# A change to a kernel

A Trainium2 kernel in raw Bass. Each change is traced through the code before it is run; then its result is given, and at the end why.

## The inputs

From the reference program:

~~~python
kernel_name = 'mk_early_fusion_d2_tok_img1024_r4_8a9f63'
~~~

The reference program's inputs, by name, type and shape:

~~~text
x: float32 [32, 3, 96, 96]
txt: float32 [32, 32, 256]
L0_tok_W: float32 [256, 768]
L0_tok_b: float32 [256]
L0_attn_Wq: float32 [256, 256]
L0_attn_bq: float32 [256]
L0_attn_Wk: float32 [256, 256]
L0_attn_bk: float32 [256]
L0_attn_Wv: float32 [256, 256]
L0_attn_bv: float32 [256]
L0_attn_Wo: float32 [256, 256]
L0_attn_bo: float32 [256]
L0_ffn_router_w: float32 [64, 256]
L0_ffn_e_bias: float32 [64]
L0_ffn_Wg: float32 [64, 256, 128]
L0_ffn_Wu: float32 [64, 256, 128]
L0_ffn_Wd: float32 [64, 128, 256]
L0_ffn_SWg: float32 [256, 256]
L0_ffn_SWu: float32 [256, 256]
L0_ffn_SWd: float32 [256, 256]
L1_attn_W_A: float32 [16, 256]
L1_attn_W_V: float32 [256, 256]
L1_attn_W_O: float32 [256, 256]
L1_attn_b_O: float32 [256]
L1_ffn_W1: float32 [8, 256, 1024]
L1_ffn_b1: float32 [8, 1024]
L1_ffn_W2: float32 [8, 1024, 256]
L1_ffn_b2: float32 [8, 256]
L1_ffn_Wr: float32 [256, 8]
L1_ffn_br: float32 [8]
~~~

## The kernel

This version passes the check below. Parts that the changes do not touch are left out, as marked.

~~~python
import concourse.bass as bass
from concourse import mybir
from contextlib import ExitStack
import numpy as np
P = 128
D = 256
DC = D // P
B = 32
NPATCH = 36
NTXT = 32
S = NPATCH + NTXT
T = B * S
NT = T // P
PIN = 768
PC = PIN // P
H = 16
HD = D // H
HC = H // DC
# ... lines 19 to 24 left out
REPLACED = -3e38
# ... lines 26 to 29 left out
HALF = P // 2
# ... lines 31 to 51 left out
ABLK = 4
UNITS = ABLK * DC
# ... lines 54 to 66 left out
def constants():
# ... lines 68 to 98 left out
    at, cols = {}, 0
    for name, a in parts.items():
        at[name] = (cols, a.shape[0], a.shape[1])
# ... lines 102 to 107 left out
def early_fusion(nc, a, out, upto=99):
    ctx = ExitStack()
    with ctx:
        k = {}
        def sb(name, shape, dt=fp32, stack=ctx):
            return stack.enter_context(nc.sbuf_tensor(name, shape, dt))
# ... lines 114 to 116 left out
        _, at = constants()
        cst = sb("cst", [P, a["consts"].shape[1]])
        logit1 = sb("logit1", [P, NT, E1])
        late = dict(w_a=sb("late_w_a", [P, DC, H]), w_v=sb("late_w_v", [P, DC, D]), w_o=sb("late_w_o", [P, DC, D]),
# ... lines 121 to 128 left out
        k.update(out=out, stage_sems=[], h=h, xn=xn, xT=xT, cst=cst, sb=sb, logit1=logit1, late=late, attn=attn,
# ... lines 130 to 142 left out
def sems(nc, k, prefix, names):
    made = [nc.alloc_semaphore(f"{prefix}_{n}") for n in names.split()]
    k["stage_sems"] += made
    return made
def ring_sems(nc, k, name, n):
    return sems(nc, k, name, " ".join(str(i) for i in range(n)))
# ... lines 149 to 152 left out
def embed_and_norm(nc, a, k):
# ... lines 154 to 158 left out
    with ExitStack() as st:
        sb = lambda n, s, d=fp32: k["sb"](n, s, d, st)
# ... lines 161 to 170 left out
        (consts_in, bias_in, attn_in, txt_in, sums, moved, txt_placed, turned, placed, stated, measured, eps_set, rooted, inverted,
         normed, turned_back, turn_moved) = sems(
# ... lines 173 to 181 left out
        ident = k["const"]("ident")
        with nc.Block() as block:
            @block.sync
            def _(sp):
# ... lines 186 to 198 left out
                sp.dma_start(attn["bo"][:, :], a["bo"].broadcast_to([P, D])).then_inc(attn_in, 16)
            @block.scalar
            def _(act):
# ... lines 202 to 207 left out
                def move_sums(i):
                    for m in range(DC):
                        n = i * DC + m
                        act.wait_ge(sums, n + 1)
                        nc.scalar.activation(
                            hT[:, m, i * EBLK:(i + 1) * EBLK, 0:NPATCH],
                            ps[:, n % 2, 0:COLS].rearrange("p (b s) -> p b s", s=NPATCH),
                            ACT.Identity, bias=bias[:, m:m + 1]).then_inc(moved, 1)
# ... lines 216 to 219 left out
                def move_turned(i):
                    for t in range(*BATCHES[i]):
                        act.wait_ge(turned_back, t + 1)
                        nc.scalar.activation(xT[:, :, t * P:(t + 1) * P],
                                             pn[:, t % 3, 0:D].rearrange("p (c n) -> p c n", c=DC),
                                             ACT.Copy).then_inc(turn_moved, 1)
# ... lines 226 to 240 left out
            def _(pe):
                def sum_patches(i):
                    if i:
                        pe.wait_ge(patches_in[i], 16)
                    for m in range(DC):
# ... lines 246 to 254 left out
                        mm.then_inc(sums, 1)
                def turn(i):
                    pe.wait_ge(moved, (i + 1) * DC)
                    for t in range(*BATCHES[i]):
                        if t >= 3:
                            pe.wait_ge(placed, t - 2)
                        for c in range(DC):
                            mm = nc.tensor.transpose(pt[:, t % 3, c * P:(c + 1) * P],
                                                     hflat[:, c, t * P:(t + 1) * P], ident)
                        mm.then_inc(turned, 1)
                def turn_back(i):
                    for t in range(*BATCHES[i]):
                        pe.wait_ge(normed, t + 1)
                        if t >= 3:
                            pe.wait_ge(turn_moved, t - 2)
                        for c in range(DC):
                            mm = nc.tensor.transpose(pn[:, t % 3, c * P:(c + 1) * P],
                                                     xn[:, t, c * P:(c + 1) * P], ident)
# ... lines 273 to 283 left out
            def _(dve):
                for i in range(NB):
                    lo, hi = BATCHES[i]
                    for n in range(lo, hi + 2):
                        if n < hi:
                            dve.wait_ge(turned, n + 1)
                            nc.vector.tensor_copy(h[:, n, :], pt[:, n % 3, 0:D]).then_inc(placed, 1)
                        if lo <= n - 1 < hi:
                            dve.wait_ge(placed, n)
                            nc.vector.bn_stats(stats[:, n - 1, :], h[:, n - 1, :]).then_inc(stated, 1)
                        if lo <= n - 2 < hi:
                            dve.wait_ge(stated, n - 1)
                            nc.vector.bn_aggr(mv[:, n - 2, :], stats[:, n - 2, :]).then_inc(measured, 1)
                    dve.wait_ge(rooted, i + 1)
                    nc.vector.reciprocal(rstd[:, lo:hi], std[:, lo:hi]).then_inc(inverted, 1)
                    dve.wait_ge(measured, hi)
                    dve.wait_ge(inverted, i + 1)
                    for t in range(lo, hi):
                        nc.vector.tensor_scalar(xn[:, t, :], h[:, t, :], mv[:, t, 0:1], rstd[:, t:t + 1],
                                                ALU.subtract, ALU.mult).then_inc(normed, 1)
def window_attention(nc, a, k, m, aT, wo):
    h, xT = k["h"], k["xT"]
# ... lines 306 to 317 stand in the diff
        w_in = k["attn_in"]
        xb = sb("xb", [P, DC, CB])
# ... lines 320 to 341 stand in the diff
        first_jobs, mid_jobs = list(enumerate(JOBS)), list(enumerate(JOBS))
        last_jobs = list(enumerate(JOBS[:-2])) + [None, None]
        n_first, n_mid = len(JOBS), len(JOBS)
        PRO = 2
        def job_count(blk, n):
            return PRO + n if isinstance(blk, int) and blk == 0 else PRO + n_first + (blk - 1) * n_mid + n
        def blocks(eng, body):
            body(0, first_jobs)
            with eng.Fori(1, NBLK - 1, 1) as blk:
                body(blk, mid_jobs)
            body(NBLK - 1, last_jobs)
        with nc.Block() as block:
            @block.sync
            def _(sp):
                sp.dma_start(wo[:, :, :], a["wo"]).then_inc(m["routing_in"], 16)
                sp.dma_start(m["router"][:, :, :], a["router"]).then_inc(m["routing_in"], 16)
                sp.dma_start(m["e_bias"][:, :], a["e_bias"].broadcast_to([P, E0])).then_inc(m["routing_in"], 16)
                sp.dma_start(m["up"][:, :, :], a["shared_up"]).then_inc(m["routing_in"], 16)
                sp.dma_start(m["down"][:, :, :], a["shared_down"]).then_inc(m["routing_in"], 16)
            @block.gpsimd
            def _(pool):
                nc.gpsimd.tensor_copy(xb[:, :, :], xT[:, :, 0:CB]).then_inc(block_copied, 1)
                head_of = k["const"]("head_of").unsqueeze(2).broadcast_to([P, PER, S])
                pool.wait_ge(w_in, 112)
                def shift(unit, slot4, slot2):
                    pool.wait_ge(peaked, unit + 1)
                    nc.gpsimd.tensor_tensor(probs[:, slot4, :, :], probs[:, slot4, :, :],
                                            peak[:, slot2, :].unsqueeze(2).broadcast_to([S, HC, S]),
                                            ALU.subtract).then_inc(shifted, 1)
                def body(blk, table):
                    for step in range(UNITS):
                        c, b = step // ABLK, step % ABLK
                        if c == 0:
                            if isinstance(blk, int) and blk == 0:
                                pool.wait_ge(jobs_moved, PRO)
                            else:
                                pool.wait_ge(jobs_moved, job_count(blk, 0))
                        else:
                            pool.wait_ge(jobs_moved, job_count(blk, JOBS.index(("k1", 1)) + 1))
                        if not (isinstance(blk, int) and blk == 0 and step < 2):
                            pool.wait_ge(scored, blk * UNITS + step - 1)
                        nc.gpsimd.tensor_tensor(
                            kheads[:, step % 2, :, :],
                            kT[:, c, b * S:(b + 1) * S].unsqueeze(1).broadcast_to([P, PER, S]),
                            head_of, ALU.mult).then_inc(keys_spread, 1)
                        if not (isinstance(blk, int) and blk == 0 and step == 0):
                            shift(blk * UNITS + step - 1, (step - 1) % 4, (step - 1) % 2)
                        if step == 6 and table is not last_jobs:
                            pool.wait_ge(jobs_done, job_count(blk, JOBS.index(("v", 3)) + 1))
                            nc.gpsimd.tensor_copy(xb[:, :, :], xT[:, :, bass.ds((blk + 1) * CB, CB)])\
                                .then_inc(block_copied, 1)
                blocks(pool, body)
                shift(NBLK * UNITS - 1, 3, 1)
            @block.tensor
            def _(pe):
                def project(w, m, cols):
                    for c in range(DC):
                        mm = nc.tensor.matmul(pjob[:, 0:CB], w[:, c, m * P:(m + 1) * P], cols(c),
# ... lines 400 to 402 left out
                project(wq, 0, lambda c: xT[:, c, 0:CB])
                pe.wait_ge(jobs_moved, 1)
                project(wk, 0, lambda c: xT[:, c, 0:CB])
                def do_job(blk, n, job):
                    kind, which = job
                    pe.wait_ge(jobs_moved, job_count(blk, n))
                    if kind == "v":
                        if which == 0:
                            pe.wait_ge(block_copied, blk + 1)
                        for c in range(DC):
                            mm = nc.tensor.matmul(pjob[0:S, 0:D], xb[:, c, which * S:(which + 1) * S], wv[:, c, :],
                                                  start=(c == 0), stop=(c == DC - 1))
                        mm.then_inc(jobs_done, 1)
                    else:
                        ahead = 0 if which else 1
                        project(wq if kind[0] == "q" else wk, which,
                                lambda c: xT[:, c, bass.ds((blk + ahead) * CB, CB)])
                def turn(unit, slot4, slot2, first):
                    pe.wait_ge(exped, unit + 1)
                    if not first:
                        pe.wait_ge(turn_moved, unit)
                    for hd in range(HC):
                        mm = nc.tensor.transpose(pturn[0:S, hd // 4, (hd % 4) * S:(hd % 4 + 1) * S],
                                                 probs[:, slot4, hd, :], ident[0:S, 0:S])
                    mm.then_inc(turned, 1)
                def weigh(unit, slot2, img, c, first):
# ... lines 429 to 444 stand in the diff
                        c, b = step // ABLK, step % ABLK
                        if step == 0:
                            pe.wait_ge(jobs_moved, job_count(blk, 0))
                        pe.wait_ge(keys_spread, blk * UNITS + step + 1)
                        if not (start and step < 1):
                            pe.wait_ge(masked, blk * UNITS + step)
                        if step == 4:
                            pe.wait_ge(jobs_moved, job_count(blk, JOBS.index(("q1", 1)) + 1))
                        for g in range(STRIPS):
                            strip = slice(g * STRIP, (g + 1) * STRIP)
                            mm = nc.tensor.matmul(pscore[0:S, g, 0:PER * S], qT[strip, c, b * S:(b + 1) * S],
                                                  kheads[strip, step % 2, :, :].rearrange("p m n -> p (m n)"),
                                                  start=True, stop=True)
                        mm.then_inc(scored, 1)
# ... lines 459 to 464 stand in the diff
                            v = (step - 3) % UNITS
# ... lines 466 to 487 stand in the diff
                    for step in range(UNITS):
                        unit = blk * UNITS + step
                        scores = pscore[0:S, :, 0:PER * S].rearrange("q g (m n) -> q g m n", n=S)
                        dve.wait_ge(scored, unit + 1)
                        if not (start and step < 4):
                            dve.wait_ge(turned, unit - 3)
                        if not (start and step < 2):
                            dve.wait_ge(shifted, unit - 1)
                        nc.vector.tensor_tensor(probs[:, step % 4, :, :].rearrange("q (g m) n -> q g m n", m=PER), scores,
                                                k["const"]("mask").unsqueeze(1).unsqueeze(1)
                                                .broadcast_to([S, STRIPS, PER, S]), ALU.add).then_inc(masked, 1)
                        dve.wait_ge(masked, unit + 1)
                        nc.vector.tensor_reduce(peak[:, step % 2, :], probs[:, step % 4, :, :], AX.X, ALU.max)\
                            .then_inc(peaked, 1)
                        if not (start and step < 3):
                            normalise(unit - 3, (step - 3) % 2, start and step < 5)
# ... lines 504 to 513 stand in the diff
                    normalise(NBLK * UNITS + step - 3, (step - 3) % 2)
            @block.scalar
            def _(act):
                scale = float(HD) ** -0.5
                def move_job(blk, n, job):
                    kind, which = job
                    act.wait_ge(jobs_done, job_count(blk, n + 1))
# ... lines 521 to 530 stand in the diff
                        nc.scalar.activation(dst[:, which, :], pjob[:, 0:CB], ACT.Identity,
                                             bias=bias[:, which:which + 1]).then_inc(jobs_moved, 1)
                def place_out(blk, step):
# ... lines 534 to 541 stand in the diff
                    nc.scalar.activation(probs[:, slot, :, :], probs[:, slot, :, :], ACT.Exp, scale=scale)\
                        .then_inc(exped, 1)
                def move_turned(unit, slot):
                    act.wait_ge(turned, unit + 1)
                    nc.scalar.activation(four(probsT[:, slot, :, :]),
                                         pturn[0:S, :, 0:4 * S].rearrange("q g (m n) -> q g m n", n=S),
                                         ACT.Copy).then_inc(turn_moved, 1)
                act.wait_ge(w_in, 112)
                act.wait_ge(jobs_done, 1)
                nc.scalar.activation(qT[:, 0, :], pjob[:, 0:CB], ACT.Identity, bias=bq[:, 0:1]).then_inc(jobs_moved, 1)
                act.wait_ge(jobs_done, 2)
                nc.scalar.activation(kT[:, 0, :], pjob[:, 0:CB], ACT.Identity, bias=bk[:, 0:1]).then_inc(jobs_moved, 1)
                def body(blk, table):
                    start = isinstance(blk, int) and blk == 0
                    for step in range(UNITS):
                        unit = blk * UNITS + step
                        if not (start and step < 1):
                            exp(unit - 1, (step - 1) % 4)
                        if table[step]:
                            move_job(blk, *table[step])
                        if not (start and step < 2):
                            move_turned(unit - 2, step % 2)
                        if not (start and step < 4):
                            place_out(blk, step)
                blocks(act, body)
                n_units = NBLK * UNITS
                for step in range(4):
                    place_out(NBLK, step)
                    if step < 1:
                        exp(n_units - 1, 3)
                    if step < 2:
                        move_turned(n_units + step - 2, step % 2)
def places(k, st, name, E, K, n_slots):
    sb = lambda n, s, d=fp32: k["sb"](f"{name}_{n}", s, d, st)
    return dict(
        E=E, K=K, n_slots=n_slots, token="token" if K == K0 else "token_1",
        chosen=sb("chosen", [P, NT, E]),
        chosen_b=sb("chosen_b", [P, NT, E], bf16),
        before_b=sb("before_b", [P, P], bf16),
        ones_b=sb("ones_b", [P, P], bf16),
        iota_h=sb("iota_h", [P, SLOTS0], fp16),
        rank=sb("rank", [P, NT, E]),
        sums_b=sb("sums_b", [P, 3, E], bf16),
        tiles=sb("tiles", [P, E]), tiles_i=sb("tiles_i", [P, E], i32),
        zeros=sb("zeros", [P, E]), ends=sb("ends", [P, E]), base=sb("base", [P, E]),
        rest=sb("rest", [P, E]), half_ends=sb("half_ends", [P, E]), limit=sb("limit", [P, E]), shift=sb("shift", [P, E]),
        first_pair=sb("first_pair", [P, 1]), full_below=sb("full_below", [P, 2]), half_below=sb("half_below", [P, 2]),
        slot8=sb("slot8", [P, NT, 8]),
        slot=sb("slot", [P, NT, K]), slot_i=sb("slot_i", [P, NT, K], i32),
        hi_i=sb("hi_i", [P, NT, K], i32), lo_i=sb("lo_i", [P, NT, K], i32),
        hi_pair=sb("hi_pair", [P, NT, K, 2], fp16), lo_pair=sb("lo_pair", [P, NT, K, 2], fp16),
        below=sb("below", [P, E]), tile_expert=sb("tile_expert", [P, 2]),
    )
def count_places_1(nc, dve, link, r, prank, ptotal, ranks_ready, totals_ready):
# ... lines 596 to 598 left out
    link(nc.vector.tensor_tensor_scan(upto[:, :], r["carry"][:, :], ptotal, 0.0, ALU.mult, ALU.add))
    by_expert = upto[:, :].rearrange("p (e t) -> p e t", t=NT)
    by_tile = upto[:, :].rearrange("p (e t) -> p t e", t=NT)
    total = by_expert[:, :, NT - 1]
    vs = nc.vector.tensor_scalar
    every = lambda x: x[:, :].unsqueeze(1).broadcast_to([P, NT, E1])
# ... lines 605 to 607 left out
    vs(r["rest"][:, :], r["tiles"][:, :], float(P), None, ALU.mult)
    link(nc.vector.tensor_tensor_scan(r["ends"][:, :], r["tiles"][:, :], r["zeros"][:, :], 0.0, ALU.add, ALU.add))
    vs(r["limit"][:, :], r["ends"][:, :], float(P), None, ALU.mult)
# ... lines 611 to 613 left out
    vs(r["base"][:, :], r["base"][:, :], float(P), None, ALU.mult)
    link(nc.vector.tensor_tensor_scan(r["half_ends"][:, :], r["rest"][:, :], r["zeros"][:, :], 0.0, ALU.add, ALU.add))
    link(vt(r["shift"][:, :], r["half_ends"][:, :], r["rest"][:, :], ALU.subtract))
    link(nc.vector.scalar_tensor_tensor(r["shift"][:, :], r["shift"][:, :], 0.5, r["ends"][:, :], ALU.mult, ALU.subtract))
    link(vs(r["shift"][:, :], r["shift"][:, :], r["first_pair"][:, 0:1], float(P), ALU.add, ALU.mult))
    dve.wait_ge(ranks_ready, 1)
    link(vt(r["rank"][:, :, :], prank.rearrange("p (t e) -> p t e", e=E1), by_tile, ALU.add))
    link(vt(r["rank"][:, :, :], r["rank"][:, :, :], every(r["base"]), ALU.add))
    link(vt(r["moved"][:, :, :], r["rank"][:, :, :], every(r["limit"]), ALU.is_ge))
    link(vt(r["moved"][:, :, :], r["moved"][:, :, :], every(r["shift"]), ALU.mult))
    link(vt(r["rank"][:, :, :], r["rank"][:, :, :], r["moved"][:, :, :], ALU.add))
    link(vt(r["rank"][:, :, :], r["rank"][:, :, :], r["chosen"][:, :, :], ALU.mult))
    link(nc.vector.tensor_reduce(r["slot"][:, :, 0], r["rank"][:, :, :], AX.X, ALU.max))
# ... lines 627 to 643 left out
def one_hots_1(nc, dve, k, r, link, hot):
    vt = nc.vector.tensor_tensor
    iota = r["iota_h"]
    for lo, hi in HOT_PARTS:
# ... lines 648 to 652 left out
        vt(r["hi_hot"][:, lo:hi, :], r["hi_is"][:, lo:hi, :], wide(r["token_h"], SLOTS1), ALU.mult).then_inc(hot, 1)
# ... lines 654 to 660 left out
def count_places(nc, dve, link, r, pcount, ptotal, beyond, ranks_ready, totals_ready):
    E, K = r["E"], r["K"]
# ... lines 663 to 680 left out
    for t0, n, ap in banks(pcount, E):
        last = vt(r["rank"][:, t0:t0 + n, :], ap, wide(r["base"], n), ALU.add)
# ... lines 683 to 687 left out
    for t in range(NT):
        last = nc.vector.max(r["slot8"][:, t, :], r["rank"][:, t, :])
    link(last)
    link(nc.vector.tensor_scalar(r["slot_i"][:, :, :], r["slot8"][:, :, 0:K], 1.0, None, ALU.subtract))
    nc.vector.tensor_scalar(r["slot"][:, :, :], r["slot8"][:, :, 0:K], 1.0, None, ALU.subtract)
# ... lines 693 to 713 left out
        mm = nc.tensor.matmul(prow[:, q * P:(q + 1) * P], r["tile_expert"][:, q:q + 1], k["const"]("ident"),
                              start=True, stop=True)
# ... lines 716 to 722 left out
def attention_and_mixture_0(nc, a, k):
    with ExitStack() as st:
        sb = lambda n, s, d=fp32: k["sb"](f"m0_{n}", s, d, st)
# ... lines 726 to 732 left out
        with ExitStack() as js:
# ... lines 734 to 737 left out
            m["routing_in"], = sems(nc, k, "m0j", "routing_in")
            aT = jb("aT", [P, DC, T])
# ... lines 740 to 746 left out
def join_and_route(nc, k, m, r, aT, wo):
    h, xn, xT = k["h"], k["xn"], k["xT"]
    ident = k["const"]("ident")
# ... lines 750 to 754 left out
    with ExitStack() as rs:
# ... lines 756 to 759 left out
        biased = rb("biased", [P, NT, E0])
# ... lines 761 to 775 left out
        pup = rs.enter_context(nc.psum_tensor("m0_pup", [P, 2, 512], fp32))
        pdown = rs.enter_context(nc.psum_tensor("m0_pdown", [P, 2, 512], fp32))
        pcount = rs.enter_context(nc.psum_tensor("m0_pcount", [P, 3, 512], fp32))
        ptable = rs.enter_context(nc.psum_tensor("m0_ptable", [P, 512], fp32))
        pproj, pturn = pup, pdown
        prow = pcount[0:1, 2, 128:128 + 2 * P]
        (projected, added, stated, measured, eps_set, rooted, inverted, normed, turned, turn_moved, rows_out, logits, scored,
         chain, chosen_ready, summed, set_up, ranks, totals, hot, hot_used, tabled, experts_counted, row_turned, up_done,
         low_found, low_ready, up_moved, hid_ready, down_done, down_moved, shared_added, marked, weighed) = sems(
# ... lines 785 to 787 left out
        with nc.Block() as block:
# ... lines 789 to 795 left out
            def _(pool):
# ... lines 797 to 803 left out
                for t in range(SHARED_EARLY):
# ... lines 805 to 807 left out
                    nc.gpsimd.tensor_tensor(hid[:, t % 2, :], gate_act[:, t % 2, :], up_sb[:, t % 2, :],
                                            ALU.mult).then_inc(hid_ready, 1)
# ... lines 810 to 818 left out
                nc.gpsimd.tensor_tensor(coef[:, :, :], score[:, :, :], r["chosen"][:, :, :], ALU.mult).then_inc(weighed, 1)
            @block.scalar
            def _(act):
# ... lines 822 to 826 left out
                for n, (lo, hi) in enumerate(BATCHES):
                    act.wait_ge(measured, hi)
                    nc.scalar.activation(std[:, lo:hi], mv[:, lo:hi, 1], ACT.Sqrt, bias=eps[:, 0:1]).then_inc(rooted, 1)
                    for t in range(lo, hi):
                        act.wait_ge(turned, t + 1)
                        nc.scalar.activation(xT[:, :, t * P:(t + 1) * P],
                                             pturn[:, t % 2, 0:D].rearrange("p (c n) -> p c n", c=DC),
                                             ACT.Copy).then_inc(turn_moved, 1)
# ... lines 835 to 852 left out
            def _(pe):
# ... lines 854 to 860 left out
                def turn(t):
                    pe.wait_ge(normed, t + 1)
                    if t >= 2:
                        pe.wait_ge(turn_moved, t - 1)
# ... lines 865 to 867 left out
                def route(t):
                    pe.wait_ge(turn_moved, t + 1)
# ... lines 870 to 891 left out
                def counts_of_bank(bank):
                    for u in range(7):
                        t, n = bank * 8 + u, 7 - u
                        last = bank == 0 and u == 6
# ... lines 896 to 937 left out
            def _(dve):
# ... lines 939 to 947 left out
                def normalise(n):
                    lo, hi = BATCHES[n]
                    dve.wait_ge(rooted, n + 1)
                    nc.vector.reciprocal(rstd[:, lo:hi], std[:, lo:hi]).then_inc(inverted, 1)
                    dve.wait_ge(measured, hi)
                    dve.wait_ge(inverted, n + 1)
                    for t in range(lo, hi):
                        nc.vector.tensor_scalar(xn[:, t, :], h[:, t, :], mv[:, t, 0:1], rstd[:, t:t + 1],
                                                ALU.subtract, ALU.mult).then_inc(normed, 1)
# ... lines 957 to 1000 left out
                for t in range(NT):
                    last = nc.vector.max(best8[:, t, :], biased[:, t, :])
                link(last)
                for t in range(NT):
                    last = nc.vector.match_replace(r["rank"][:, t, :], best8[:, t, :], biased[:, t, :], REPLACED)
# ... lines 1006 to 1057 left out
def expert_tiles_0(nc, a, k, ids, tile_expert_row, x_rows, y_rows, r, coef, wt):
    ident = k["const"]("ident")
# ... lines 1060 to 1074 left out
    with ExitStack() as es:
        sb = lambda n, s, d=fp32: k["sb"](f"x0_{n}", s, d, es)
# ... lines 1077 to 1085 left out
        pturn = es.enter_context(nc.psum_tensor("x0_pturn", [P, 3, 512], fp32))
        pup = es.enter_context(nc.psum_tensor("x0_pup", [P, 3, 512], fp32))
        pdown = es.enter_context(nc.psum_tensor("x0_pdown", [P, 2, 512], fp32))
        (indexed, gathers, turned, turn_moved, up_done, gated, hid_ready, down_done, down_moved, late_in, weighed) = sems(
# ... lines 1090 to 1093 left out
        with nc.Block() as block:
# ... lines 1095 to 1101 left out
            def _(sp):
# ... lines 1103 to 1111 left out
                late = k["late"]
                for name in ("w_a", "w_v", "w_o", "wr"):
                    sp.dma_start(late[name][:, :, :], a[name]).then_inc(late_in, 16)
                sp.dma_start(late["b_o"][:, :], a["b_o"].broadcast_to([P, D])).then_inc(late_in, 16)
                sp.dma_start(late["br"][:, :], a["br"].broadcast_to([P, E1])).then_inc(late_in, 16)
# ... lines 1117 to 1125 left out
            def _(pool):
                def take_ids(n, s):
                    nc.gpsimd.tensor_copy(idx[:, s:s + 1], ids[:, bass.ds(column(n, s), 1)]).then_inc(indexed, 1)
                def body(first, n, _):
                    for s in range(R):
                        ahead, at = (n, s + 1) if s + 1 < R else (n + 1, 0)
                        if not (isinstance(ahead, int) and ahead == ROUNDS):
                            if not first or s + 1 == R:
                                pool.wait_ge(x_in[at], ahead * 16)
                            take_ids(ahead, at)
                        if not first or s >= LEAD:
                            pool.wait_ge(turn_moved, n * R + s - LEAD + 1)
# ... lines 1138 to 1145 left out
            def _(pe):
# ... lines 1147 to 1151 left out
                def up(j, s, rnd, bank):
# ... lines 1153 to 1156 left out
                    pe.wait_ge(turn_moved, j + 1)
                    for side, (lane, _) in enumerate(sides):
                        for m in range(2):
                            for c in range(DC):
                                at = c * P + side * wide
                                for rows in range(0, P, wide):
                                    first = (m * DC + c) * I0 + rows
# ... lines 1164 to 1168 left out
                def down(j, s, early):
# ... lines 1170 to 1174 left out
                    for side, (lane, _) in enumerate(sides):
                        rows = slice(side * wide, (side + 1) * wide)
# ... lines 1177 to 1194 left out
            def _(act):
                def move_turned(j, s, bank):
                    act.wait_ge(turned, j + 1)
                    nc.scalar.activation(xt[:, s, :], pturn[:, bank, 0:D], ACT.Copy).then_inc(turn_moved, 1)
                def silu(j, s, bank):
                    act.wait_ge(up_done, j + 1)
                    nc.scalar.activation(gate[:, s, :], pup[:, bank, 0:P], ACT.Silu).then_inc(gated, 1)
                def store_y(n, s):
                    act.wait_ge(down_moved, n * R + s + 1)
                    act.dma_start(y_rows[bass.ds(column(n, s) * P, P), :], y[:, s, :]).then_inc(y_out[s], 16)
# ... lines 1205 to 1221 left out
            def _(dve):
# ... lines 1223 to 1231 left out
                def choice_norm(part):
# ... lines 1233 to 1240 left out
                    else:
                        ins = nc.vector.scalar_tensor_tensor(coef[:, :, :], coef[:, :, :], SCALE0,
# ... lines 1243 to 1245 left out
                def choice_part(t, part):
                    dve.wait_ge(weighed, 4 + 3 * t + part)
                    if part == 0:
                        ins = nc.vector.tensor_tensor(same[:, :, :], r["rank"][:, t, :].unsqueeze(1).broadcast_to([P, K0, E0]),
                                                      r["slot8"][:, t, :].unsqueeze(2).broadcast_to([P, K0, E0]),
                                                      ALU.is_equal)
                    elif part == 1:
                        ins = nc.vector.tensor_tensor(same[:, :, :], same[:, :, :],
# ... lines 1254 to 1281 left out
def roll_layer(nc, a, k, r, wt, y_rows, shared_up, shared_down):
    h, xn, xT, late, logit1 = k["h"], k["xn"], k["xT"], k["late"], k["logit1"]
    x_rows = k["x_rows_1"]
    ident = k["const"]("ident")
# ... lines 1286 to 1312 left out
    with ExitStack() as st:
        sb = lambda n, s, d=fp32: k["sb"](f"rl_{n}", s, d, st)
# ... lines 1315 to 1325 left out
        aT = xT
# ... lines 1327 to 1334 left out
        (indexed, set_up, added, in_measured, out_measured, logged, rooted, scaled, normed, turned, turn_moved, z_done, z_moved,
         z_shifted, exped, z_normed, z_turned, zt_moved, zf_done, zf_moved, v_done, v_moved, forwarded, terms,
         inverted, out_moved, projected, proj_added, logits, rows_out, chain) = sems(
# ... lines 1338 to 1340 left out
        sh_up, sh_gated, sh_hid, sh_down, sh_added = sems(nc, k, "rl", "sh_up sh_gated sh_hid sh_down sh_added")
# ... lines 1342 to 1346 left out
        weights_in, = sems(nc, k, "rl", "weights_in")
        w1, w2, _, _ = k["late_weights"]
        with nc.Block() as block:
# ... lines 1350 to 1363 left out
            def _(pool):
                nc.gpsimd.tensor_copy(idx[:, :], r["slot"][:, :, :].rearrange("p t k -> p (t k)")).then_inc(indexed, 1)
# ... lines 1366 to 1378 left out
                def second_half(g, kk):
                    if kk == 1:
                        pool.wait_ge(v_done, 2 * g)
                    elif kk == 3 and g >= 2:
                        pool.wait_ge(inverted, 2 * g - 3)
                    elif kk == 5 and g >= 2:
                        pool.wait_ge(inverted, 2 * g - 2)
# ... lines 1386 to 1410 left out
            def _(pe):
# ... lines 1412 to 1525 left out
                for i in range(STEPS):
                    g1, g2, g3 = i - 1, i - 2, i - 3
                    has1, has2 = 0 <= g1 < NG, 0 <= g2 < NG
                    outs = tiles_out(g3)
# ... lines 1530 to 1582 left out
            def _(act):
# ... lines 1584 to 1599 left out
                def root(kind, ts):
                    which, a, z = int(kind == "out"), ts[0], ts[-1] + 1
# ... lines 1602 to 1606 left out
                def normalise(kind, ts):
                    which = int(kind == "out")
# ... lines 1609 to 1643 left out
                for i in range(STEPS):
                    g1, g2, g3 = i - 1, i - 2, i - 3
                    has1, has2 = 0 <= g1 < NG, 0 <= g2 < NG
                    ins, outs = tiles_in(g1), tiles_out(g3)
# ... lines 1648 to 1678 left out
            def _(dve):
# ... lines 1680 to 1692 left out
                def measure(kind, t):
                    which = int(kind == "out")
# ... lines 1695 to 1697 left out
                def scale(kind, ts):
                    which, a, z = int(kind == "out"), ts[0], ts[-1] + 1
# ... lines 1700 to 1748 left out
                for i in range(STEPS):
                    g1, g2, g3 = i - 1, i - 2, i - 3
                    has1, has2 = 0 <= g1 < NG, 0 <= g2 < NG
                    outs, now = tiles_out(g3), tiles_in(i)
# ... lines 1753 to 1792 left out
        sb = lambda n, s, d=fp32: k["sb"](f"m1_{n}", s, d, st)
# ... lines 1794 to 1805 left out
        r["slot"], r["slot_i"] = sb("slot", [P, NT, 1]), sb("slot_i", [P, NT, 1], i32)
# ... lines 1807 to 1908 left out
def expert_tiles_1(nc, a, k, r, ids, ids_out, tile_expert_row, x_rows, w1, w2, guessed_in, gate_out):
    ident = k["const"]("ident")
    R = 2
    HB = 4
    PAIRED = LANES1 - 2
# ... lines 1914 to 1922 left out
    with ExitStack() as es:
        sb = lambda n, s, d=fp32: k["sb"](f"x1_{n}", s, d, es)
# ... lines 1925 to 1930 left out
        pturn = es.enter_context(nc.psum_tensor("x1_pturn", [P, R, 512], fp32))
        pup = es.enter_context(nc.psum_tensor("x1_pup", [P, R, FC1 // HB, 512], fp32))
        pdown = es.enter_context(nc.psum_tensor("x1_pdown", [P, R, 512], fp32))
        (turned, turn_moved, up_done, hid_ready, down_done, down_moved, finished) = sems(
            nc, k, "x1", "turned turn_moved up_done hid_ready down_done down_moved finished")
# ... lines 1936 to 1940 left out
        with nc.Block() as block:
            @block.sync
            def _(sp):
# ... lines 1944 to 1948 left out
                def load_down(e, l, fresh):
                    sp.dma_start(w2[l], a["w2"][bass.ds(e, 1), :, :, :].rearrange("o p c n -> (o p) c n"),
                                 cond=fresh).then_inc(w2_in[l], 16)
                    rows = slice(0, P) if l < PAIRED else slice((l - PAIRED) * HALF, (l - PAIRED + 1) * HALF)
# ... lines 1953 to 2012 left out
            def _(pe):
# ... lines 2014 to 2021 left out
                def up(j):
# ... lines 2023 to 2027 left out
                    for half in range(FC1 // HB):
                        if j >= R:
                            pe.wait_ge(hid_ready, (j - R) * 2 + half + 1)
                        for f in range(HB):
                            for side, (l, _) in enumerate(sides):
                                for c in range(DC):
                                    for rows in range(0, P, wide):
                                        first, to, at = (half * HB + f) * P + rows, f * P + side * wide, c * P + side * wide
# ... lines 2036 to 2039 left out
                def down(j):
# ... lines 2041 to 2046 left out
                    for f in range(FC1):
                        if f % HB == 0:
                            pe.wait_ge(hid_ready, j * 2 + f // HB + 1)
                        for side, (l, _) in enumerate(sides):
                            rows = slice(side * wide, (side + 1) * wide)
# ... lines 2052 to 2062 left out
            def _(act):
                for j in range(SLOTS1):
# ... lines 2065 to 2074 left out
                    for f in range(FC1):
                        if f % HB == 0:
                            act.wait_ge(up_done, j * 2 + f // HB + 1)
                        for side, (l, _) in enumerate(sides):
                            at = (f % HB) * P + side * wide
# ... lines 2080 to 2100 left out
def layout(np, x, txt, L0_tok_W, L0_tok_b, L0_attn_Wq, L0_attn_bq, L0_attn_Wk, L0_attn_bk, L0_attn_Wv, L0_attn_bv,
# ... lines 2102 to 2104 left out
    def rows(w):
# ... lines 2106 to 2109 left out
    img = np.asarray(x).reshape(B, 3, 6, 16, 6, 16).transpose(3, 5, 1, 0, 2, 4).reshape(PIN, B * NPATCH)
# ... lines 2111 to 2146 left out
~~~

## The check

Each version is built for the chip and then run in the instruction-level simulator with its race detector on. The run must end, and the outputs must be finite and agree with the reference within bounds. A version can fail by a data race, a semaphore race, a deadlock, NaN or inf, wrong values, a read of memory that it has not written, or a refusal by the build. The simulator fills memory that was never written with NaN and refuses most reads of bytes that still belong to an earlier tile.

## Change 1, to the kernel above

~~~diff
--- before.py
+++ after.py
@@ -306,12 +306,7 @@
     ident = k["const"]("ident")
     NBLK = B // ABLK
     CB = ABLK * S
-    TILE = 2 * HD
-    BANK = HC // 2 * TILE + HD
-    def head_cols(c, m):
-        bank = 2 * c + m // (HC // 2)
-        first = bank * BANK - bank % 2 * HD + m % (HC // 2) * TILE
-        return slice(first, first + TILE)
+    HW = HD + 1
     with ExitStack() as st:
         sb = lambda n, s, d=fp32: k["sb"](f"wa_{n}", s, d, st)
         wq, wk, wv, bq, bk, bv, bo = (k["attn"][n] for n in ("wq", "wk", "wv", "bq", "bk", "bv", "bo"))
@@ -320,22 +315,23 @@
         qT = sb("qT", [P, DC, CB])
         kT = sb("kT", [P, DC, CB])
         kheads = sb("kheads", [P, 2, PER, S])
-        vals = sb("vals", [S, ABLK, 2 * DC * BANK])
-        ones = sb("ones", [S, 3 * HD])
+        vals = sb("vals", [S, ABLK, H, HW])
         probs = sb("probs", [S, 4, HC, S])
         probsT = sb("probsT", [S, 2, HC, S])
         peak = sb("peak", [S, 2, HC])
-        invsum = sb("invsum", [P, 2, S])
-        outs = sb("outs", [P, 2, S])
+        invsum = sb("invsum", [S, 2, HC])
+        outs = sb("outs", [S, 2, HC, HD])
         s_attn = st
         pscore = s_attn.enter_context(nc.psum_tensor("wa_scores", [P, STRIPS, 512], fp32))
         pturn = s_attn.enter_context(nc.psum_tensor("wa_turn", [P, 2, 512], fp32))
         pout = s_attn.enter_context(nc.psum_tensor("wa_out", [P, 512], fp32))
         pjob = s_attn.enter_context(nc.psum_tensor("wa_job", [P, 512], fp32))
         (block_copied, keys_spread, vals_set, scored, masked, turned, weighted, jobs_done, jobs_moved, placed,
-         peaked, shifted, exped, turn_moved, inverted, normalised, biased, ones_all) = sems(
+         peaked, shifted, exped, turn_moved, inverted, normalised, biased, out_turned) = sems(
             nc, k, "wa", "block_copied keys_spread vals_set scored masked turned weighted jobs_done "
-            "jobs_moved placed peaked shifted exped turn_moved inverted normalised biased ones_all")
+            "jobs_moved placed peaked shifted exped turn_moved inverted normalised biased out_turned")
+        pout_heads = pout[0:S, 0:HC * HW].rearrange("q (m y) -> q m y", y=HW)
+        pplace = pturn[:, 1, 4 * S:5 * S]
         def four(ap):
             return ap.rearrange("q (g m) n -> q g m n", g=2)
         JOBS = [("k1", 1), ("q1", 1), ("v", 0), ("v", 1), ("v", 2), ("v", 3), ("k0", 0), ("q0", 0)]
@@ -429,16 +425,17 @@
                     pe.wait_ge(turn_moved, unit + 1)
                     if not first:
                         pe.wait_ge(normalised, unit)
-                    if first:
-                        pe.wait_ge(vals_set, 2)
-                    for sums in range(2):
-                        for hd in range(HC):
-                            rows = slice(hd % (HC // 2) * TILE, (hd % (HC // 2) + 1) * TILE)
-                            late = hd // (HC // 2)
-                            of = ones[:, late * HD:late * HD + TILE] if sums else vals[:, img, head_cols(c, hd)]
-                            mm = nc.tensor.matmul(pout[rows, sums * S:(sums + 1) * S], of, probsT[:, slot2, hd, :],
-                                                  start=(late == 0), stop=(late == 1))
+                    for hd in range(HC):
+                        mm = nc.tensor.matmul(pout[0:S, hd * HW:(hd + 1) * HW], probsT[:, slot2, hd, :],
+                                              vals[:, img, c * HC + hd, :], start=True, stop=True)
                     mm.then_inc(weighted, 1)
+                def turn_out(unit, slot2, first):
+                    pe.wait_ge(normalised, unit + 1)
+                    pe.wait_ge(turn_moved, unit + 2)
+                    if not first:
+                        pe.wait_ge(placed, unit)
+                    nc.tensor.transpose(pplace, outs[:, slot2, :, :].rearrange("q m n -> q (m n)"), ident[0:S, 0:S])\
+                        .then_inc(out_turned, 1)
                 def body(blk, table):
                     start = isinstance(blk, int) and blk == 0
                     for step in range(UNITS):
@@ -459,6 +456,8 @@
                         if table[step]:
                             do_job(blk, *table[step])
                         unit = blk * UNITS + step
+                        if not (start and step < 4):
+                            turn_out(unit - 4, step % 2, start and step == 4)
                         if not (start and step < 2):
                             turn(unit - 2, (step - 2) % 4, step % 2, start and step == 2)
                         if not (start and step < 3):
@@ -466,22 +465,25 @@
                             weigh(unit - 3, (step - 3) % 2, v % ABLK, v // ABLK, start and step == 3)
                 blocks(pe, body)
                 n_units = NBLK * UNITS
-                for step in range(3):
+                for step in range(4):
+                    turn_out(n_units + step - 4, step % 2, False)
                     if step < 2:
                         turn(n_units + step - 2, (step - 2) % 4, step % 2, False)
-                    v = (step - 3) % UNITS
-                    weigh(n_units + step - 3, (step - 3) % 2, v % ABLK, v // ABLK, False)
+                    if step < 3:
+                        v = (step - 3) % UNITS
+                        weigh(n_units + step - 3, (step - 3) % 2, v % ABLK, v // ABLK, False)
             @block.vector
             def _(dve):
                 def add_bias(t):
                     nc.vector.tensor_tensor(h[:, t, :], h[:, t, :], bo[:, :], ALU.add).then_inc(biased, 1)
                 def normalise(unit, slot, early=False):
                     dve.wait_ge(weighted, unit + 1)
-                    nc.vector.reciprocal(invsum[:, slot, :], pout[:, S:2 * S]).then_inc(inverted, 1)
+                    nc.vector.reciprocal(invsum[:, slot, :], pout_heads[:, :, HD]).then_inc(inverted, 1)
                     dve.wait_ge(inverted, unit + 1)
                     if not early:
-                        dve.wait_ge(placed, unit - 1)
-                    nc.vector.tensor_tensor(outs[:, slot, :], pout[:, 0:S], invsum[:, slot, :], ALU.mult)\
+                        dve.wait_ge(out_turned, unit - 1)
+                    nc.vector.tensor_tensor(outs[:, slot, :, :], pout_heads[:, :, 0:HD],
+                                            invsum[:, slot, :].unsqueeze(2).broadcast_to([S, HC, HD]), ALU.mult)\
                         .then_inc(normalised, 1)
                 def body(blk, table):
                     start = isinstance(blk, int) and blk == 0
@@ -504,10 +506,7 @@
                         if start:
                             for t in range(2 * step, 2 * step + 2):
                                 add_bias(t)
-                nc.vector.memset(vals[:, :, :], 0.0).then_inc(vals_set, 1)
-                nc.vector.memset(ones[:, :], 1.0).then_inc(ones_all, 1)
-                dve.wait_ge(ones_all, 1)
-                nc.vector.memset(ones[:, HD:2 * HD], 0.0).then_inc(vals_set, 1)
+                nc.vector.memset(vals[:, :, :, :], 1.0).then_inc(vals_set, 1)
                 blocks(dve, body)
                 add_bias(NT - 1)
                 for step in range(3):
@@ -521,10 +520,8 @@
                     if kind == "v":
                         if isinstance(blk, int) and blk == 0 and which == 0:
                             act.wait_ge(vals_set, 1)
-                        by_tile = vals[:, which, :].rearrange("s (b x) -> s b x", x=BANK)[:, :, 0:HC // 2 * TILE]\
-                            .rearrange("s b (j y) -> s b j y", y=TILE)
-                        nc.scalar.activation(by_tile[:, :, :, 0:HD],
-                                             pjob[0:S, 0:D].rearrange("s (b j v) -> s b j v", b=2 * DC, v=HD),
+                        nc.scalar.activation(vals[:, which, :, 0:HD],
+                                             pjob[0:S, 0:D].rearrange("s (m v) -> s m v", v=HD),
                                              ACT.Copy).then_inc(jobs_moved, 1)
                     else:
                         dst, bias = (qT, bq) if kind[0] == "q" else (kT, bk)
@@ -534,8 +531,8 @@
                     back = (step - 4) % UNITS
                     c, b = back // ABLK, back % ABLK
                     at_blk = blk if step >= 4 else blk - 1
-                    act.wait_ge(normalised, blk * UNITS + step - 3)
-                    nc.scalar.activation(aT[:, c, bass.ds(at_blk * CB + b * S, S)], outs[:, step % 2, :], ACT.Identity,
+                    act.wait_ge(out_turned, blk * UNITS + step - 3)
+                    nc.scalar.activation(aT[:, c, bass.ds(at_blk * CB + b * S, S)], pplace, ACT.Identity,
                                          bias=bv[:, c:c + 1]).then_inc(placed, 1)
                 def exp(unit, slot):
                     act.wait_ge(shifted, unit + 1)
~~~

### Trace

1. The hunks, in order.
- Head of `window_attention`: `TILE`, `BANK` and `head_cols` go, and `HW = HD + 1` = 17 arrives.
- Buffers: `vals` becomes [68, 4, 16, 17], `ones` goes, `invsum` becomes [68, 2, 8] and `outs` [68, 2, 8, 16]. Semaphore `ones_all` is replaced by `out_turned`. `pout_heads` views `pout` columns 0..135. `pplace` is `pturn[:, 1, 272:340]`.
- `weigh`: the operands swap sides, and the `vals_set` wait goes. `turn_out` is new.
- PE body and tail: `turn_out` calls are added, and the tail grows from 3 to 4 steps.
- DVE: `normalise` uses the new shapes and waits on `out_turned`. One memset of 1.0 replaces three memsets.
- ACT: the move of v uses a new view, and `place_out` reads `pplace` after `out_turned`.

2. Constants: S = 68, HD = 16, HC = 8, ABLK = 4, UNITS = 8. NBLK = 32 // 4 = 8, so `n_units` = 64.

3. `vals` and its ones column. The memset writes all 4 × 16 × 17 values and raises `vals_set` to 1. ACT waits `vals_set >= 1` before the first v move, which overwrites columns 0:16 only. Does PE still see the ones column after losing `pe.wait_ge(vals_set, 2)`? At step 3 of block 0, `do_job` waits `jobs_moved >= PRO + 3` = 5, which covers the v0 move, itself after the memset. That closes the first read. Images 1 and 2 are covered likewise by the `do_job` waits at steps 4 and 5, and image 3 by step 6 in blocks that have a job there.

4. Overwriting `vals` in the next block: image 1 is last weighed for the old block at step 0 (v = 5) and moved at step 3, after that step's `jobs_done`. Image 0 is last weighed at step 7 and moved at step 2. PE matmuls complete in program order, as the Trainium skill's TensorE page states, so `jobs_done` covers the earlier reads.

5. `weigh` operands: the stationary operand is `probsT[:, slot2, hd, :]`, [68 keys, 68 queries], and the moving operand is [68, 17]. The output is [68, 17] at column hd × 17, ending at 136, inside one bank. Each matmul has `start=True, stop=True`. A later start clears bits in the bank, but no later matmul accumulates, so data stays. Column 16 holds the row sum. Legal.

6. `normalise`: `reciprocal` reads `pout_heads[:, :, HD]`, [68, 8], and waits `inverted` before the use. `tensor_tensor` has one PSUM input. `outs` slot reuse: unit u waits `out_turned >= u - 1`, meaning `turn_out(u - 2)` has finished. Units 0 and 1 are `early`. Slots: `normalise(unit - 3, (step - 3) % 2)` and `turn_out(unit - 4, step % 2)` use the unit's parity in both places.

7. `turn_out` transposes [68, 128] into [128, 68] with the 68 × 68 identity, and shapes agree. `pplace` shares bank 1 with `turn`. Can PE write bank 1 while ACT reads it? At global step u, `turn_out(u - 4)` waits `turn_moved >= u - 2`, so the move of unit u - 3 is done, and `placed >= u - 4`, so `place_out` of unit u - 5 is done. `turn(u - 2)` follows. ACT reads `pplace` of unit u - 4 only after `move_turned(u - 2)`, which waited for `turned >= u - 1`. The next PE write to the bank is `turn_out(u - 3)`, which waits `placed >= u - 3`. The bank alternates cleanly.

8. Steady-state progress, at global step 20. PE runs `turn_out(16)`: it needs `normalised >= 17` (DVE step 19, after `weigh(16)` on PE step 19), `turn_moved >= 18` (ACT step 19, `move_turned(17)`, after `turn(17)` on PE step 19), and `placed >= 16` (ACT step 19, `place_out` of unit 15, after `turn_out(15)` on PE step 19). All come from earlier PE steps. First trip, step 4: `turn_out(0)` needs `turn_moved >= 2`, met at ACT step 3. No cycle in the body.

9. Is the tail also satisfiable? `pe.wait_ge(turn_moved, unit + 2)` with unit = 64 + step - 4:
- step 0: unit 60, needs 62;
- step 1: unit 61, needs 63;
- step 2: unit 62, needs 64;
- step 3: unit 63, needs 65.

10. How many increments does `turn_moved` get? Only `move_turned` carries `.then_inc(turn_moved, 1)`. In the ACT body it runs for every step except steps 0 and 1 of block 0: 64 - 2 = 62. The ACT tail adds it `if step < 2`: `move_turned(64 + 0 - 2)` and `move_turned(64 + 1 - 2)`, units 62 and 63. The total is 64. The semaphore is allocated for this function under prefix `wa`, and the same-named one in `embed_and_norm` is a separate local with its own prefix.

11. Does any later call supply a 65th? The tail of `turn` runs for step 0 and 1 only, so `turned` also ends at 64, and the printed ACT program has no further `move_turned`. The wait for 65 at PE tail step 3 cannot be met. ACT's last `place_out(8, 3)` waits `out_turned >= 8 * 8 + 3 - 3` = 64, which needs the blocked transpose of unit 63. PE and ACT both stop. In the body the same wait is harmless because a later unit's turn always precedes it; for unit 63 no unit 64 exists.

12. Head order in `aT`, the remaining place. The removed `weigh` put head hd at rows (hd % 4) × 32 + (hd // 4) × 16: `head_cols` shifts odd banks by -HD, so heads 0 and 4 share the first 32 rows, and the order is 0, 4, 1, 5, 2, 6, 3, 7. The new `outs` flattened as `(m n)` gives order 0..7. The consumers of `aT`, `wo` and `bv`, come from inputs that the diff does not alter, so rows would not match what the passing code fed them. `layout`'s lines are left out, but the order changes whatever they hold. That would be wrong values, had the kernel ended.

13. Weighing. The unreachable wait is certain on every schedule: 65 demanded, 64 supplied, at the last tail step of attention. The head-order fault also looks certain, but the outputs are compared only after the run ends, and the run does not end. The forecast is a hang in `turn_out` for unit 63.

Verdict before the run: it deadlocks (chance of passing: 2 in 100).

### Result

The version failed with a data race.

~~~text
PsumBankConflict: PSUM bank conflict (core 0): Activation READ(wa_turn) and the earlier PE WRITE(wa_turn) both use PSUM bank 5, partitions 0-31, and nothing orders them: the earlier instruction is PE instruction #1553 and engine Activation is only synchronized with PE instructions through #1545.
Prior Instruction I-1475 :  PE Matmult out=[dt.float32@wa_turn_set+716:[[1024, 68], [1, 68]]] in=[dt.float32@cst_set:[[951, 68], [1, 68]], dt.float32@wa_probs_set+1564:[[2176, 68], [1, 68]]] start_tensor_calc=True stop_tensor_calc=True is_transpose=True tile_size=(128, 128) tile_position=(0, 0)  update:S[wa_turned]++1
Current Instruction I-2119 : ACT Activation wait:S[wa_out_turned]>=61 out=[dt.float32@m0_aT_set+4080:[[4352, 128], [1, 68]]] in=[dt.float32@wa_turn_set+784:[[1024, 128], [1, 68]], dt.float32@late_b1_set+5:[[16, 128], [1, 1]], 1, 0] func=ActivationFunctionType.Identity  update:S[wa_placed]++1
~~~

## Trying a fix

Activation waits `wa_out_turned` >= 61: this is tail `place_out(NBLK, 0)` reading unit 60 from `pplace`. That wait covers PE only through #1545, `turn_out(60)`. The next eight transposes, through #1553 at offset 716, are `turn(62)` in the same bank. The body calls `move_turned` first, whose `turned` wait covers them; the tail calls `place_out` first, harmless until the change moved its source into `pturn`. A repair must put the read after `turned` >= 63, and the body's order does that in the tail. The same tail also holds the wait of step 11 for 65 of 64 increments; unit 63 needs only 64. Step 12's head order holds too: permuting the columns that `weigh` writes restores the rows of `aT` without touching `wo` or `bv`.

~~~diff
--- before.py
+++ after.py
@@ -427,10 +427,11 @@
                         pe.wait_ge(normalised, unit)
                     for hd in range(HC):
-                        mm = nc.tensor.matmul(pout[0:S, hd * HW:(hd + 1) * HW], probsT[:, slot2, hd, :],
+                        at = hd % (HC // 2) * 2 + hd // (HC // 2)
+                        mm = nc.tensor.matmul(pout[0:S, at * HW:(at + 1) * HW], probsT[:, slot2, hd, :],
                                               vals[:, img, c * HC + hd, :], start=True, stop=True)
                     mm.then_inc(weighted, 1)
-                def turn_out(unit, slot2, first):
+                def turn_out(unit, slot2, first, ahead=2):
                     pe.wait_ge(normalised, unit + 1)
-                    pe.wait_ge(turn_moved, unit + 2)
+                    pe.wait_ge(turn_moved, unit + ahead)
                     if not first:
                         pe.wait_ge(placed, unit)
@@ -467,5 +468,5 @@
                 n_units = NBLK * UNITS
                 for step in range(4):
-                    turn_out(n_units + step - 4, step % 2, False)
+                    turn_out(n_units + step - 4, step % 2, False, 1 if step == 3 else 2)
                     if step < 2:
                         turn(n_units + step - 2, (step - 2) % 4, step % 2, False)
@@ -564,9 +565,9 @@
                 n_units = NBLK * UNITS
                 for step in range(4):
-                    place_out(NBLK, step)
                     if step < 1:
                         exp(n_units - 1, 3)
                     if step < 2:
                         move_turned(n_units + step - 2, step % 2)
+                    place_out(NBLK, step)
 def places(k, st, name, E, K, n_slots):
     sb = lambda n, s, d=fp32: k["sb"](f"{name}_{n}", s, d, st)
~~~

Tail `place_out` of units 60 and 61 now follows `move_turned` of units 62 and 63, so PE has left the bank; for units 62 and 63 no later `turn` exists. `turn_out(63)` waits for 64, which is supplied. The tail order adds no cycle, because `turn(62)` and `turn(63)` need no placement beyond those already made. Head 4 lands second, as before. The remaining risk is a dependence on left-out lines, which looks small. Chance of passing: 88 in 100.

The patched version passed the check.

The run confirms the patch as a whole on the simulator; it was not run on a chip, and no hunk was tested alone. The patch cures the fault and keeps the change. In ACT's tail it holds `place_out(60)` back until after `move_turned(62)`, and `place_out(61)` until after `move_turned(63)`.

Of the eight transposes of `turn(62)`, only the last four, heads 4 to 7, write the bank of `pplace`; the first four write `pturn[0:S, 0, ...]`, the bank before it. "A repair must put the read after `turned` >= 63" is too strict: the two accesses need an order, and in the tail `turn(62)` could instead wait for `placed` >= 61, and `turn(63)` for `placed` >= 62.

"The same tail also holds the wait": that wait is in PE's tail, not ACT's. `turn(63)` also follows the wait `placed >= 61`, which ACT's tail step 0 supplies.

## Why change 1 failed

The deciding rule, in the Trainium skill's PSUM page, is that two engines must not use one bank × quadrant unordered, even at different columns. Before the change `place_out` read `outs` in SBUF, so its place in the tail did not matter.

A chip could go wrong here too: that page measures `PSUM_COLLISION` and wrong reads when such accesses overlap.

The trace in hindsight. Step 7 went wrong: "ACT reads `pplace` of unit u - 4 only after `move_turned(u - 2)`". That holds in ACT's body but was assumed for the tail, whose unchanged lines call `place_out(NBLK, step)` first. Its next sentence fails there too: the next PE write to the bank is `turn(62)`, not `turn_out(64 - 3)`, that is unit 61. Laying PE's and ACT's tail step 0 side by side would have shown it. Step 13 then ranked the hang first, although it lies at tail step 3 and the conflict at step 0.

Steps 9 to 11 recount correctly, and step 12's head order stands; neither fault was reported by a run. The patched version has neither: `1 if step == 3 else 2` asks for 64, and `at` places the heads in the order 0, 4, 1, 5, 2, 6, 3, 7.

Step 3 left image 3 open in the last block, which has no job at step 6. It closes because `weigh` waits `turn_moved`, raised after that v move on ACT.

To carry over. When a read or a write moves into a PSUM bank that another engine also uses, check the bank's order separately in the loop body and in each unrolled tail, including tail lines the diff leaves alone.
